# A change to a kernel

A Trainium2 kernel in raw Bass. Each change is traced through the code before it is run; then its result is given, and at the end why.

## The inputs

From the reference program:

~~~python
kernel_name = 'mk_prb_d1_jaxref_r4_8826d1'
_drawn_inputs = setup_inputs
def setup_inputs(seed: int=0):
    np.random.seed(seed)
    _w = jnp.asarray
    def _L0_attn_setup():
        import jax, jax.numpy as jnp
        import numpy as np
        DT_RANK = 64
        D_STATE = 16
        DIM_INNER = 256
        IN_FEATURES = 256
        def _combine(c1, c2):
            a1, b1 = c1
            a2, b2 = c2
            return (a1 * a2, a2 * b1 + b2)
        key = jax.random.key(seed)
        ks = jax.random.split(key, 4)
        B, L = (4, 512)
        x = jax.random.normal(ks[0], (B, L, IN_FEATURES), dtype=jnp.float32)
        W_deltaBC = jax.random.normal(ks[1], (DT_RANK + 2 * D_STATE, IN_FEATURES), dtype=jnp.float32) / np.sqrt(IN_FEATURES)
        W_dt = jax.random.normal(ks[2], (DIM_INNER, DT_RANK), dtype=jnp.float32) / np.sqrt(DT_RANK)
        b_dt = jax.random.normal(ks[3], (DIM_INNER,), dtype=jnp.float32) * 0.01
        A_log = jnp.log(jnp.tile(jnp.arange(1, D_STATE + 1, dtype=jnp.float32), (DIM_INNER, 1)))
        D_param = jnp.ones((DIM_INNER,), dtype=jnp.float32)
        return {'x': x, 'W_deltaBC': W_deltaBC, 'W_dt': W_dt, 'b_dt': b_dt, 'A_log': A_log, 'D_param': D_param}
    _L0_attn_in = _L0_attn_setup()
    def _L0_ffn_setup():
        import jax, jax.numpy as jnp
        import numpy as np
        B, S, H, E, K, F = (4, 512, 256, 8, 128, 1024)
        key = jax.random.key(seed)
        k0, k1, k2, k3 = jax.random.split(key, 4)
        sc = lambda d: 1.0 / np.sqrt(d).astype(np.float32)
        return {'x': jax.random.normal(k0, (B, S, H), jnp.float32), 'Wg': jax.random.normal(k1, (E, H), jnp.float32) * sc(H), 'W1': jax.random.normal(k2, (E, H, F), jnp.float32) * sc(H), 'b1': jnp.zeros((E, F), jnp.float32), 'W2': jax.random.normal(k3, (E, F, H), jnp.float32) * sc(F), 'b2': jnp.zeros((E, H), jnp.float32)}
    _L0_ffn_in = _L0_ffn_setup()
    _d = {'L0_attn_x': _L0_attn_in['x'], 'L0_attn_W_deltaBC': _L0_attn_in['W_deltaBC'], 'L0_attn_W_dt': _L0_attn_in['W_dt'], 'L0_attn_b_dt': _L0_attn_in['b_dt'], 'L0_attn_A_log': _L0_attn_in['A_log'], 'L0_attn_D_param': _L0_attn_in['D_param'], 'L0_ffn_Wg': _L0_ffn_in['Wg'], 'L0_ffn_W1': _L0_ffn_in['W1'], 'L0_ffn_b1': _L0_ffn_in['b1'], 'L0_ffn_W2': _L0_ffn_in['W2'], 'L0_ffn_b2': _L0_ffn_in['b2']}
    _x0 = _d['L0_attn_x']
    _d['L0_attn_x'] = jax.random.normal(jax.random.fold_in(jax.random.key(seed), 1), (32, 512, 256), dtype=_x0.dtype)
    del _x0
    return _d
def setup_inputs(seed=0):
    import zlib
    import numpy as np
    out = dict(_drawn_inputs(seed))
    spreads = {'L0_attn_D_param': (1.0, 0.2), 'L0_ffn_b1': (0.0, 0.8), 'L0_ffn_b2': (0.0, 0.764)}
    factors = {'L0_attn_b_dt': 8.0}
    for name, (base, spread) in spreads.items():
        noise = np.random.default_rng([zlib.crc32(name.encode()), seed]).standard_normal(out[name].shape)
        drawn = base * np.exp(spread * noise) if base else spread * noise
        out[name] = jnp.asarray(drawn.astype(out[name].dtype))
    for name, factor in factors.items():
        out[name] = (out[name] * factor).astype(out[name].dtype)
    return out
~~~

## The kernel

This version passes the check below. Parts that the changes do not touch are left out, as marked.

~~~python
import numpy as np
import concourse.bass as bass
from concourse import mybir
from contextlib import ExitStack
F32 = mybir.dt.float32
BF16 = mybir.dt.bfloat16
F32R = mybir.dt.float32r
U32 = mybir.dt.uint32
I32 = mybir.dt.int32
ALU = mybir.AluOpType
ACT = mybir.ActivationFunctionType
AX = mybir.AxisListType
P = 128
NB, T, D = 32, 512, 256
R, N = 64, 16
E, K, F = 8, 128, 1024
TC, HC, FC = T // P, D // P, F // P
BC = R + 2 * N
HALF = NB // 2
UB = 2
UT = UB * K
SLOTS = 4
STEPS = N // SLOTS
BODY = 4
BU = BODY * SLOTS
NJ = NB // BODY
NU = NB * SLOTS
LATE = 6
EPS = 1e-5
GATE = 4
ROWS = 2 * GATE
EARLY = tuple(range(HALF + ROWS + 2, NB + 3)) + (NB + 4, NB + 6)
LEAD = len(EARLY)
def wait(eng, sem, value):
    if not (isinstance(value, int) and value <= 0):
        eng.wait_ge(sem, value)
def there(index, count):
    return not isinstance(index, int) or 0 <= index < count
def build(nc, x, wdbc, wdt, bdt, alog, dpar, wg, w1, b1, w2, b2, out):
    ctx = ExitStack()
    with ctx:
        def sb(name, shape, dt=F32):
            return ctx.enter_context(nc.sbuf_tensor(name, shape, dt))
        def bank(name):
            return ctx.enter_context(nc.psum_tensor(name, [P, 512], F32))
        def sem(name):
            return ctx.enter_context(nc.semaphore(name))
        xn_rows = nc.dram_tensor("xn_rows", [NB * T, D], F32, kind="Internal").ap()
        xn_cols = nc.dram_tensor("xn_cols", [NB, P, HC, T], F32, kind="Internal").ap()
# ... lines 50 to 55 left out
        ident = sb("ident", [P, P])
        pick = sb("pick", [3 * 2 * N, 2 * N], BF16)
        ones3 = sb("ones3", [3, P], BF16)
        neg_half = sb("neg_half", [P, TC])
        wdbc_sb = sb("wdbc_sb", [P, HC, BC])
        wdt_sb = sb("wdt_sb", [R, D])
        wdt_hi = sb("wdt_hi", [R, D], F32R)
        wdt_lo = sb("wdt_lo", [R, D], F32R)
        bdt_sb = sb("bdt_sb", [P, HC])
        a_sb = sb("a_sb", [P, HC, N])
        dpar_sb = sb("dpar_sb", [P, HC])
        wg_sb = sb("wg_sb", [P, HC, E])
        b1_all = sb("b1_all", [P, 2, E * FC])
        b1_st = sb("b1_st", [P, 2, FC])
# ... lines 70 to 77 left out
        skip = sb("skip", [P, HC, T])
        state = sb("state", [P, 2, HC, T])
        prod = sb("prod", [P, 4, HC, T])
        ysum = sb("ysum", [P, 2, HC, T])
        zabs = sb("zabs", [P, HC, T])
        yrow = sb("yrow", [P, TC, D])
        low_hi = sb("low_hi", [R, T], F32R)
        low_lo = sb("low_lo", [R, T], F32R)
        bc_hi = sb("bc_hi", [P, T], BF16)
        bc_mid = sb("bc_mid", [P, T], BF16)
        bc_rest = sb("bc_rest", [P, T])
        bcs = sb("bcs", [3 * 2 * N, 2, T], BF16)
        ex = sb("ex", [P, 2, UB, D])
        ext = sb("ext", [P, 2, HC, UT])
        hid = sb("hid", [P, 2, FC, UT])
        og = sb("og", [P, 2, UB, D])
        idx_all = sb("idx_all", [P, 2 * P], U32)
# ... lines 95 to 102 left out
        at = [0]
        def small(*shape):
            n = int(np.prod(shape))
            at[0] += n
            t = hflat[:, at[0] - n:at[0]]
            return t.rearrange("p (a b) -> p a b", a=shape[0]) if len(shape) == 2 else t.rearrange(
                "p (a b c) -> p a b c", a=shape[0], b=shape[1])
# ... lines 110 to 124 left out
        bank_o = bank("bank_o")
        bank_t = bank("bank_t")
        bank_x = ctx.enter_context(nc.psum_tensor("bank_x", [P, HC * T], F32))
        bank_l = [bank("bank_l0"), bank("bank_l1")]
# ... lines 129 to 133 left out
        row_made = sem("row_made")
        consts_set = sem("consts_set")
        zero_set = sem("zero_set")
        wide_set = sem("wide_set")
        a_exp = sem("a_exp")
        a_made = sem("a_made")
        wdt_split = sem("wdt_split")
        b2_step = sem("b2_step")
        b2_moved = sem("b2_moved")
        x_in = [sem(f"x_in{i}") for i in range(4)]
        resid_out = [sem(f"resid_out{i}") for i in range(2)]
        rows_out = [sem(f"rows_out{i}") for i in range(4)]
        cols_out = [sem(f"cols_out{i}") for i in range(2)]
# ... lines 147 to 165 left out
        picks = sem("picks")
        picks_tr = sem("picks_tr")
        picks_done = sem("picks_done")
        xnt_in = [sem(f"xnt_in{i}") for i in range(2)]
        bc_proj = sem("bc_proj")
        hi_done = sem("hi_done")
        low_hi_done = sem("low_hi_done")
        low_lo_done = sem("low_lo_done")
        rest_done = sem("rest_done")
        mid_done = sem("mid_done")
        lo_done = sem("lo_done")
        hi_moved = sem("hi_moved")
        mid_moved = sem("mid_moved")
        z_done = sem("z_done")
        z_taken = sem("z_taken")
        sp_step = sem("sp_step")
        delta_done = sem("delta_done")
        du_done = sem("du_done")
        skip_done = sem("skip_done")
        decay_done = sem("decay_done")
        b_ready = sem("b_ready")
        c_ready = sem("c_ready")
        bx_done = sem("bx_done")
        scan_done = sem("scan_done")
# ... lines 190 to 198 left out
        idx_staged = sem("idx_staged")
# ... lines 200 to 207 left out
        turn = {name: sem(f"turn_{name}") for name in ("sp", "pool", "dve", "pe")}
        def both(emit, count):
            def run(eng):
                emit(0)
                with eng.Fori(1, count - 1) as i:
                    emit(i)
                emit(count - 1)
                emit(count)
            return run
        def through(emit, count):
            for j in range(count + 1):
                emit(j)
        block = ctx.enter_context(nc.Block())
        @block.sync
        def _(sp):
            def held(sem, value):
                wait(sp, sem, value)
                if not isinstance(value, int):
                    sp.sem_inc(turn["sp"], 1)
            def load_w1(e, par, free):
                held(up_done, free)
                sp.dma_start(w1_sb[:, par], w1_tiles[e]).then_inc(w1_in[par], 16)
            def load_w2(e, par, free):
                held(down_done, free)
                sp.dma_start(w2_sb[:, par], w2_tiles[e]).then_inc(w2_in[par], 16)
            def rows(q):
                for r in range(ROWS):
                    b = q * ROWS + r
                    if isinstance(q, int) and b == HALF + ROWS:
                        load_w1(0, 0, 0)
                    if there(b, NB):
                        held(xn_done, q * ROWS + r - 3)
                        sp.dma_start(xin[:, r % 4], x_tiles[b]).then_inc(x_in[r % 4], 16)
                    if there(b - 4, NB):
                        held(xnt_done, b * 2 - 6)
                        sp.dma_start(xn_cols[b - 4], xtr[:, r % 2]).then_inc(cols_out[r % 2], 16)
            both(rows, NB // ROWS)(sp)
            held(b2_step, 5)
            for row, part in enumerate((b2_hi, b2_mid, b2_lo)):
                sp.dma_start(b2_all[row:row + 1, :].rearrange("p (e d) -> p e d", e=E), part).then_inc(b2_moved, 16)
            load_w2(0, 0, 0)
            for r in range(2):
                held(cols_out[r], 16 * NB // 2)
            for b in range(2):
                sp.dma_start(xnt[:, b], xn_cols[b]).then_inc(xnt_in[b], 16)
            def residual(part):
                rows = slice(part * UB, part * UB + UB)
                sp.dma_start(out[rows], x[rows]).then_inc(resid_out[part * UB // HALF], 16)
            for part in range(4):
                residual(part)
            def move_parts(nb, par, used):
                held(hi_done, nb)
                held(c_ready, used)
                sp.dma_start(bcs[0:32, par], bc_hi[64:96, :]).then_inc(hi_moved, 16)
                held(mid_done, nb)
                sp.dma_start(bcs[32:64, par], bc_mid[64:96, :]).then_inc(mid_moved, 16)
            move_parts(1, 0, 0)
            for part in range(4, HALF // UB):
                residual(part)
            def main(j):
                for m in range(BODY):
                    b = j * BODY + m
                    if not there(b, NB):
                        continue
                    if there(b + 2, NB):
                        held(du_done, b + 1)
                        held(skip_done, b + 1)
                        held(bc_proj, b + 1)
                        sp.dma_start(xnt[:, m % 2], xn_cols[b + 2]).then_inc(xnt_in[m % 2], 16)
                    if m == 0:
                        load_w1((j * 2 + 1) % E, 1, j * BU * 4)
# ... lines 279 to 293 left out
        def _(pool):
            nc.gpsimd.memset(ident[:], 0.0).then_inc(ident_made, 1)
            nc.gpsimd.memset(neg_half[:], -0.5).then_inc(consts_set, 1)
            pool.wait_ge(ident_made, 1)
            nc.gpsimd.affine_select(out=ident[:], in_=ident[:], compare_op=ALU.not_equal, fill=1.0, base=0,
                                    pattern=[[-1, P]], channel_multiplier=1).then_inc(ident_made, 1)
            nc.gpsimd.iota(row_i[:, 0:1], pattern=[[0, 1]], base=0, channel_multiplier=1).then_inc(row_made, 1)
            nc.gpsimd.memset(pick[:], 0.0).then_inc(pick_made, 1)
            for part in range(3):
                pool.wait_ge(pick_made, part + 1)
                nc.gpsimd.affine_select(out=pick[:], in_=pick[:], compare_op=ALU.not_equal, fill=1.0,
                                        base=-32 * part, pattern=[[-1, 2 * N]],
                                        channel_multiplier=1).then_inc(pick_made, 1)
            def rows(q):
                for r in range(ROWS):
                    b = q * ROWS + r
                    if there(b, NB):
                        pool.wait_ge(vare_done, b + 1)
                        wait(pool, xn_done, b - 3)
                        nc.gpsimd.tensor_tensor(rstd[:, r % 4], vare[:, r % 4], neg_half[:], ALU.pow).then_inc(rstd_done, 1)
                    if there(b - 2, NB):
                        pool.wait_ge(xn_done, b - 1)
                        pool.dma_start(xn_tiles[b - 2], xno[:, (r - 2) % 4]).then_inc(rows_out[(r - 2) % 4], 16)
            both(rows, NB // ROWS)(pool)
            for r in range(4):
                pool.wait_ge(rows_out[r], 16 * NB // 4)
            def stage_idx(m, col):
                nc.gpsimd.tensor_copy(idx_st[:, m], idx_all[:, bass.ds(col, 8)]).then_inc(idx_staged, 1)
            def gather(k, sl, m, passes, ga_free):
                wait(pool, ex_tr, ga_free)
                pool.wait_ge(idx_staged, passes)
                pool.sem_inc(turn["pool"], 1)
                for i in range(UB):
                    pool.indirect_dma_start(
                        out=ex[:, k % 2, i], out_offset=None, in_=xn_rows,
                        in_offset=bass.IndirectOffsetOnAxis(ap=idx_st[:, m, 2 * sl + i:2 * sl + i + 1], axis=0),
                    ).then_inc(gathered[k % 2], 16)
            def take_delta(nb, par):
                pool.wait_ge(sp_step, nb * 2)
                nc.gpsimd.tensor_tensor(delta[:, par], delta[:, par], zabs[:], ALU.add).then_inc(delta_done, 1)
            def take_du(nb, par, loaded):
                pool.wait_ge(delta_done, nb)
                pool.wait_ge(xnt_in[par], loaded)
                nc.gpsimd.tensor_tensor(du[:, par], delta[:, par], xnt[:, par], ALU.mult).then_inc(du_done, 1)
            pool.wait_ge(picks_done, 2)
            stage_idx(0, 0)
            gather(0, 0, 0, 1, 0)
            gather(1, 1, 0, 1, 0)
            def main(j):
                for k in range(BU):
                    m, sl = k // SLOTS, k % SLOTS
# ... lines 345 to 349 left out
                    for i in range(STEPS):
                        n = sl * STEPS + i
                        s = b * N + n
                        if there(b, NB):
# ... lines 354 to 358 left out
                            else:
                                pool.wait_ge(sum_done, s)
                                first = ysum[:, m % 2]
                            nc.gpsimd.tensor_tensor(ysum[:, m % 2], first, prod[:, i], ALU.add).then_inc(sum_done, 1)
                        if sl == 3 and i == 0 and there(b, NB) and there(b + 1, NB):
                            take_delta(b + 2, (m + 1) % 2)
                            wait(pool, bx_done, b * N)
                            take_du(b + 2, (m + 1) % 2, (j * 2 + (m + 1) // 2 + 1) * 16)
                        if i == 0:
                            if sl == 2 and there(b + 1, NB):
                                wait(pool, scattered, u * 32 - 64 * 2)
                                stage_idx((m + 1) % BODY, b * 8 + 8)
                            if there(u + 2, NU):
                                nm = ((k + 2) // SLOTS) % BODY
                                gather(k, (sl + 2) % SLOTS, nm, b + (2 if sl >= 2 else 1), u + 1)
# ... lines 374 to 395 left out
        def _(act):
            for dst, src in ((wg_sb[:], wg.rearrange("(c p) e -> p c e", p=P)), (a_sb[:], alog), (b2_f, b2),
                             (wdbc_sb[:], wdbc.rearrange("(c p) m -> p c m", p=P)), (wdt_sb[:], wdt),
                             (bdt_sb[:], bdt), (dpar_sb[:], dpar)):
                act.dma_start(dst, src).then_inc(params_in, 16)
            for half in range(2):
                act.dma_start(b1_all[:, half], b1).then_inc(b1_in, 16)
            def rows(q):
                for r in range(ROWS):
                    b = q * ROWS + r
                    g, gq = q * 2 + r // GATE, r // GATE % 2
                    if isinstance(q, int) and b == 5:
                        act.wait_ge(params_in, 16 * 7)
                        nc.scalar.activation(a_sb[:], a_sb[:], ACT.Exp).then_inc(a_exp, 1)
                        nc.scalar.copy(wdt_hi[:], wdt_sb[:]).then_inc(wdt_split, 1)
                    if isinstance(q, int) and b == HALF + ROWS + 1:
                        act.wait_ge(probs_tr, 1)
                        nc.scalar.copy(work[:, 0], bank_b[:]).then_inc(work_in, 1)
                    if there(b - 1, NB):
                        i4 = (r - 1) % 4
                        act.wait_ge(shift_done, b)
# ... lines 417 to 422 left out
                    if there(b - 2, NB):
# ... lines 424 to 427 left out
                        for hc in range(HC):
                            nc.scalar.copy(xtr[:, par, hc], tr_banks[2 * par + hc][:, 0:T]).then_inc(xnt_done, 1)
                    if r % GATE == 1 and there(g - 2, NB // GATE):
                        act.wait_ge(lsh_done, g - 1)
                        nc.scalar.activation(lexp[:, gq], lsh[:, gq], ACT.Exp).then_inc(lexp_done, 1)
            both(rows, NB // ROWS)(act)
            def take_bc(nb):
                act.wait_ge(bc_proj, nb)
                wait(act, hi_moved, nb * 16 - 16)
                nc.scalar.copy(bc_hi[64:96, :], bank_t[64:96, :]).then_inc(hi_done, 1)
                wait(act, z_done, nb * 2 - 2)
                nc.scalar.copy(low_hi[:], bank_t[0:R, :]).then_inc(low_hi_done, 1)
            def take_yrow(half, taken, added):
                act.wait_ge(y_tr, taken)
                wait(act, y_added, added)
                nc.scalar.copy(yrow[:, 2 * half:2 * half + 2], bank_t[:].rearrange("p (c d) -> p c d", c=2)).then_inc(yrow_done, 1)
            def take_mid(nb):
                act.wait_ge(rest_done, nb)
                wait(act, mid_moved, nb * 16 - 16)
                wait(act, lo_done, nb - 1)
                nc.scalar.copy(bc_mid[64:96, :], bc_rest[64:96, :]).then_inc(mid_done, 1)
            def take_z(nb, par, dt):
                act.wait_ge(z_done, nb * 2 - 1 + dt)
                wait(act, delta_done, nb - 1)
                wait(act, du_done, nb - 2)
                wait(act, decay_done, (nb - 2) * 2 * N)
                nc.scalar.activation(zabs[:, dt], bank_t[:], ACT.Abs, bias=bdt_sb[:, dt:dt + 1]).then_inc(z_taken, 1)
                nc.scalar.activation(delta[:, par, dt], bank_t[:], ACT.Relu, bias=bdt_sb[:, dt:dt + 1]).then_inc(z_taken, 1)
            def softplus_exp(nb):
                act.wait_ge(z_taken, nb * 4)
                nc.scalar.activation(zabs[:], zabs[:], ACT.Exp, scale=-1.0).then_inc(sp_step, 1)
            def softplus_ln(nb):
                act.wait_ge(sp_step, nb * 2 - 1)
                nc.scalar.activation(zabs[:], zabs[:], ACT.Ln, bias=1.0).then_inc(sp_step, 1)
            def skip_term(par, loaded, used):
                act.wait_ge(xnt_in[par], loaded)
                wait(act, sum_done, used)
                for dt in range(HC):
                    i = nc.scalar.activation(skip[:, dt], xnt[:, par, dt], ACT.Copy, scale=dpar_sb[:, dt:dt + 1])
                i.then_inc(skip_done, 1)
            def decays(par, dpar_, sl, free, nb):
                act.wait_ge(delta_done, nb)
                wait(act, scan_done, free)
                for i in range(STEPS):
                    n = sl * STEPS + i
                    for dt in range(HC):
                        nc.scalar.activation(decay[:, par, i, dt, 1:T], delta[:, dpar_, dt, 1:T], ACT.Exp,
                                             scale=a_sb[:, dt, n:n + 1]).then_inc(decay_done, 1)
            def gelus(u, j, k, e2, pair):
                if pair == 0:
                    act.wait_ge(staged, j * 4 + 2 * e2 + 2)
                    wait(act, down_done, u - 1)
                act.wait_ge(up_done, u * 4 + pair + 1)
                for f in (2 * pair, 2 * pair + 1):
                    nc.scalar.activation(hid[:, k % 2, f], bank_l[pair % 2][:, (f % 2) * UT:(f % 2 + 1) * UT],
                                         ACT.Gelu_apprx_tanh, bias=b1_st[:, e2, f:f + 1]).then_inc(gelu_done, 1)
            def take_ext(k, nu, used):
                act.wait_ge(ex_tr, nu)
                wait(act, up_done, used)
                nc.scalar.copy(ext[:, k % 2], bank_t[:].rearrange("p (c t) -> p c t", c=HC)).then_inc(ext_done, 1)
            act.wait_ge(probs_tr, 2)
            nc.scalar.copy(work[:, 1], bank_l[1][:]).then_inc(work_in, 1)
            act.wait_ge(a_made, 1)
            for par in range(2):
# ... lines 492 to 506 left out
            def main(j):
                for k in range(BU):
# ... lines 509 to 511 left out
                    if k % 8 == 0 and there(u, NU):
                        wait(act, down_done, u - 8)
                        nc.scalar.copy(b1_st[:, e2], b1_all[:, :, :].rearrange("p a f -> p (a f)")[:, bass.ds(j * 2 * FC + e2 * FC, FC)]).then_inc(staged, 1)
                        nc.scalar.copy(b2_st[:, e2], b2_all[:, bass.ds((j * 2 + e2) % E * D, D)]).then_inc(staged, 1)
                    if sl == 0 and there(b, NB):
                        nc.scalar.copy(gate_st[:, m], gate_all[:, bass.ds(b * 8, 8)]).then_inc(gates_staged, 1)
                    if there(u - 2, NU):
                        act.wait_ge(down_done, u - 1)
# ... lines 520 to 556 left out
        def _(dve):
# ... lines 558 to 567 left out
            def top_round(half, t):
                nonlocal ops
                v8, i8, w = vals[:, half, 8 * t:8 * t + 8], idx_u[:, half, 8 * t:8 * t + 8], work[:, half]
                if t:
                    dve.wait_ge(round_op, last[half])
                nc.vector.max(v8, w).then_inc(round_op, 1)
                dve.wait_ge(round_op, ops + 1)
                nc.vector.max_index(i8, v8, w).then_inc(round_op, 1)
                nc.vector.match_replace(w, v8, w, -1.0).then_inc(round_op, 1)
                ops += 3
                last[half] = ops
            def parameters():
                dve.wait_ge(params_in, 16 * 7)
                nc.vector.tensor_copy(b2_hi, b2_f).then_inc(b2_step, 1)
                dve.wait_ge(b2_step, 1)
                nc.vector.tensor_tensor(b2_f, b2_f, b2_hi, ALU.subtract).then_inc(b2_step, 1)
                dve.wait_ge(b2_step, 2)
                nc.vector.tensor_copy(b2_mid, b2_f).then_inc(b2_step, 1)
                dve.wait_ge(b2_step, 3)
                nc.vector.tensor_tensor(b2_f, b2_f, b2_mid, ALU.subtract).then_inc(b2_step, 1)
                dve.wait_ge(b2_step, 4)
                nc.vector.tensor_copy(b2_lo, b2_f).then_inc(b2_step, 1)
# ... lines 590 to 593 left out
            def rows(q):
                for r in range(ROWS):
# ... lines 596 to 616 left out
                    if first:
                        dve.wait_ge(lmax_done, g - 1)
                        nc.vector.tensor_tensor(lsh[:, gq], lg, lmax[:, gq].unsqueeze(2).broadcast_to([P, TC * GATE, E]),
                                                ALU.subtract).then_inc(lsh_done, 1)
                    if second:
                        dve.wait_ge(lnorm, g * 2 - 3)
# ... lines 623 to 642 left out
                    if isinstance(q, int) and b == 2:
                        parameters()
                    if isinstance(q, int) and b in EARLY:
                        dve.wait_ge(work_in, 1)
                        top_round(0, EARLY.index(b))
            both(rows, NB // ROWS)(dve)
            def take_rest(nb):
                dve.wait_ge(hi_done, nb)
                wait(dve, lo_done, nb - 1)
                nc.vector.tensor_tensor(bc_rest[64:96, :], bank_t[64:96, :], bc_hi[64:96, :],
                                        ALU.subtract).then_inc(rest_done, 1)
            def take_low(nb):
                dve.wait_ge(low_hi_done, nb)
                wait(dve, z_done, nb * 2 - 2)
                nc.vector.tensor_tensor(low_lo[:], bank_t[0:R, :], low_hi[:].bitcast(F32),
                                        ALU.subtract).then_inc(low_lo_done, 1)
            def take_lo(nb, par, used):
                dve.wait_ge(mid_done, nb)
                wait(dve, c_ready, used)
                nc.vector.tensor_tensor(bcs[64:96, par], bc_rest[64:96, :], bc_mid[64:96, :],
                                        ALU.subtract).then_inc(lo_done, 1)
            def take_delta(nb, par):
                dve.wait_ge(sp_step, nb * 2)
                nc.vector.tensor_tensor(delta[:, par], delta[:, par], zabs[:], ALU.add).then_inc(delta_done, 1)
            def take_du(nb, par, loaded):
                dve.wait_ge(delta_done, nb)
                dve.wait_ge(xnt_in[par], loaded)
                nc.vector.tensor_tensor(du[:, par], delta[:, par], xnt[:, par], ALU.mult).then_inc(du_done, 1)
            bx = bank_x[:, :].rearrange("p (c t) -> p c t", c=HC)
            def multiply_b(s, par, b):
                dve.wait_ge(b_ready, s + 1)
                dve.wait_ge(du_done, b + 1)
                wait(dve, scan_done, s)
                nc.vector.tensor_tensor(bx, du[:, par], bank_b[:][:, None, :].broadcast_to([P, HC, T]),
                                        ALU.mult).then_inc(bx_done, 1)
            def picks_numbered(half):
                dve.wait_ge(round_op, last[half])
                nc.vector.tensor_scalar(idx_f[:, half], idx_u[:, half], row_f[:, half:half + 1], None,
                                        ALU.add).then_inc(picks, 1)
            def picks_out(half):
                dve.wait_ge(picks_tr, half + 1)
                for dst, part in ((idx_all, 0), (gate_all, 1)):
                    nc.vector.tensor_copy(dst[:, half * P:(half + 1) * P].rearrange("p (e b) -> p b e", e=E),
                                          bank_l[half][:, part * P:(part + 1) * P].rearrange("p (b e) -> p b e", e=E)
                                          ).then_inc(picks_done, 1)
            dve.wait_ge(a_exp, 1)
            nc.vector.tensor_scalar(a_sb[:], a_sb[:], -1.0, None, ALU.mult).then_inc(a_made, 1)
            dve.wait_ge(wdt_split, 1)
            nc.vector.tensor_tensor(wdt_lo[:], wdt_sb[:], wdt_hi[:].bitcast(F32), ALU.subtract).then_inc(wdt_split, 1)
            dve.wait_ge(row_made, 4)
            for r in range(4):
                dve.wait_ge(rows_out[r], 16 * NB // 4)
            dve.wait_ge(xn_tr, NB)
            nc.vector.memset(decay[:, :, :, :, 0:1], 0.0).then_inc(zero_set, 1)
            between = {1: lambda: take_rest(1), 2: lambda: take_low(1), 3: lambda: take_lo(1, 0, 0), 9: lambda: take_delta(1, 0),
                       10: lambda: take_du(1, 0, 16)}
            dve.wait_ge(work_in, 2)
            for t in range(K // 8):
                if LEAD + t < K // 8:
                    top_round(0, LEAD + t)
                if LEAD + t == K // 8:
                    picks_numbered(0)
                if t in between:
                    between[t]()
                top_round(1, t)
                if LEAD + t == K // 8:
# ... lines 709 to 713 left out
            def main(j):
                for k in range(BU):
                    m, sl = k // SLOTS, k % SLOTS
                    u, b = j * BU + k, j * BODY + m
                    if not there(b, NB):
                        continue
                    par = m % 2
                    for i in range(STEPS):
                        n = sl * STEPS + i
                        s = b * N + n
                        if sl == 1 and i == 0 and there(b + 1, NB):
                            take_rest(b + 2)
                        if sl == 1 and i == 1 and there(b + 1, NB):
                            take_low(b + 2)
                        dve.wait_ge(decay_done, s * 2 + 2)
                        dve.wait_ge(bx_done, s + 1)
                        wait(dve, prod_done, s - 1)
                        nc.vector.tensor_tensor_scan(state[:, i % 2].rearrange("p c t -> p (c t)"),
                                                     decay[:, k % 2, i].rearrange("p c t -> p (c t)"), bank_x[:, :], 0.0,
                                                     ALU.mult, ALU.add).then_inc(scan_done, 1)
                        if there(s + 1, NB * N):
                            multiply_b(s + 1, par if n < N - 1 else 1 - par, b if n < N - 1 else b + 1)
                        dve.wait_ge(c_ready, s + 1)
                        wait(dve, sum_done, s - 3)
                        dve.wait_ge(scan_done, s + 1)
                        nc.vector.tensor_tensor(prod[:, i], state[:, i % 2], bank_c[:][:, None, :].broadcast_to([P, HC, T]),
                                                ALU.mult).then_inc(prod_done, 1)
                        if sl == 1 and i == 3 and there(b + 1, NB):
                            take_lo(b + 2, (m + 1) % 2, b * N)
            through(main, NJ)
        @block.tensor
        def _(pe):
            pe.wait_ge(ident_made, 2)
            def probs_lines(half, bank_, groups):
                pe.wait_ge(probs_done, groups)
                for c in range(TC):
                    i = nc.tensor.transpose(bank_[:, c * P:(c + 1) * P],
                                            probs[:, c, half * HALF:(half + 1) * HALF, :].rearrange("p b e -> p (b e)"), ident[:])
                i.then_inc(probs_tr, 1)
            def rows(q):
                for r in range(ROWS):
# ... lines 755 to 766 left out
                    if there(b - 1, NB):
# ... lines 768 to 774 left out
                        for hc in range(HC):
                            i = nc.tensor.matmul(lg[0:GATE * E, :], wg_wide[:, hc * GATE + place], xtr[:, pp, hc],
                                                 start=(place == 0 and hc == 0), stop=(place == GATE - 1 and hc == HC - 1))
                        i.then_inc(logits_done, 1)
                    g = q * 2 + r // GATE
                    if r % GATE == 1 and there(g - 1, NB // GATE):
# ... lines 781 to 783 left out
                        for c in range(TC):
                            i = nc.tensor.transpose(bank_t[:, c * GATE * E:(c + 1) * GATE * E], lgt[:, c * P:(c + 1) * P],
                                                    ident[0:GATE * E, 0:GATE * E])
                        i.then_inc(lg_tr, 1)
            both(rows, NB // ROWS)(pe)
            def project(nb, par, loaded):
                pe.wait_ge(xnt_in[par], loaded)
                for hc in range(HC):
                    i = nc.tensor.matmul(bank_t[0:BC, :], wdbc_sb[:, hc], xnt[:, par, hc],
                                         start=(hc == 0), stop=(hc == HC - 1))
                i.then_inc(bc_proj, 1)
            def expand(nb, dt):
                pe.wait_ge(low_hi_done, nb)
                pe.wait_ge(low_lo_done, nb)
                cols = slice(dt * P, (dt + 1) * P)
                nc.tensor.matmul(bank_t[:], wdt_hi[:, cols], low_hi[:], start=True, stop=False)
                nc.tensor.matmul(bank_t[:], wdt_hi[:, cols], low_lo[:], start=False, stop=False)
                nc.tensor.matmul(bank_t[:], wdt_lo[:, cols], low_hi[:], start=False, stop=True).then_inc(z_done, 1)
            def chosen_columns(k, count, taken):
                pe.wait_ge(gathered[k % 2], count)
                wait(pe, ext_done, taken)
                for i in range(UB):
                    for hc in range(HC):
                        o = nc.tensor.transpose(bank_t[:, hc * UT + i * K:hc * UT + (i + 1) * K],
                                                ex[:, k % 2, i, hc * P:(hc + 1) * P], ident[:])
                o.then_inc(ex_tr, 1)
            def y_rows(par, half):
                for c in (2 * half, 2 * half + 1):
                    for dt in range(HC):
                        o = nc.tensor.transpose(bank_t[:, (c % 2) * D + dt * P:(c % 2) * D + (dt + 1) * P],
                                                ysum[:, par, dt, c * P:(c + 1) * P], ident[:])
                o.then_inc(y_tr, 1)
            def spread_b(s, n, par):
                wait(pe, bx_done, s)
                nc.tensor.matmul(bank_b[:], pick[:, n:n + 1].broadcast_to([3 * 2 * N, P]), bcs[:, par],
                                 start=True, stop=True).then_inc(b_ready, 1)
            def stack_whole(b):
                pe.wait_ge(hi_moved, b * 16 + 16)
                pe.wait_ge(mid_moved, b * 16 + 16)
                pe.wait_ge(lo_done, b + 1)
            pe.wait_ge(pick_made, 4)
            pe.wait_ge(consts_set, 2)
            probs_lines(1, bank_l[1], NB // GATE)
            project(1, 0, 16)
            pe.wait_ge(hi_done, 1)
            pe.wait_ge(rest_done, 1)
            pe.wait_ge(wdt_split, 2)
            expand(1, 0)
            pe.wait_ge(z_taken, 2)
            expand(1, 1)
            pe.wait_ge(work_in, 2)
            def picks_lines(half):
                pe.wait_ge(picks, half + 1)
                nc.tensor.transpose(bank_l[half][:, 0:P], idx_f[:, half], ident[:])
                nc.tensor.transpose(bank_l[half][:, P:2 * P], vals[:, half], ident[:]).then_inc(picks_tr, 1)
            picks_lines(0)
            stack_whole(0)
# ... lines 841 to 844 left out
            def main(j):
                for k in range(BU):
# ... lines 847 to 849 left out
                    for q in range(2 * STEPS):
                        s = u * STEPS + q // 2
                        n = sl * STEPS + q // 2
                        if there(b, NB):
# ... lines 854 to 857 left out
                            if q % 2 == 1:
                                wait(pe, prod_done, s)
                                nc.tensor.matmul(bank_c[:], pick[:, N + n:N + n + 1].broadcast_to([3 * 2 * N, P]),
                                                 bcs[:, m % 2], start=True, stop=True).then_inc(c_ready, 1)
                        if q == 0 and sl == 2 and there(b, NB) and there(b + 1, NB):
                            pe.wait_ge(z_taken, b * 4 + 6)
                            expand(b + 2, 1)
                        if q == 0 and sl == 3 and there(b - 1, NB):
                            pe.wait_ge(sum_done, b * N)
                            y_rows((m - 1) % 2, 0)
                        if q == 3 and there(u + 1, NU):
                            if sl == 1 and there(b + 1, NB):
                                pe.wait_ge(low_lo_done, b + 2)
                                pe.wait_ge(rest_done, b + 2)
                            if sl == 2 and there(b + 1, NB):
                                pe.wait_ge(z_taken, b * 4 + 8)
                            if sl == 3 and there(b - 1, NB):
                                pe.wait_ge(yrow_done, b * 2 - 1)
                            if sl == 0 and there(b - 2, NB):
                                pe.wait_ge(yrow_done, b * 2 - 2)
# ... lines 878 to 923 left out
_NAMES = ["x", "wdbc", "wdt", "bdt", "alog", "dpar", "wg", "w1", "b1", "w2", "b2"]
def kernel(**inputs):
# ... lines 926 to 943 left out
    for name in _NAMES:
        a = np.ascontiguousarray(laid[name])
        arrays[f"in_{name}"] = a
        args.append(nc.dram_tensor(f"in_{name}", a.shape, mybir.dt.from_np(a.dtype), kind="ExternalInput").ap())
    out = nc.dram_tensor("out_0", (NB, T, D), F32, kind="ExternalOutput").ap()
# ... lines 949 to 952 left out
~~~

## The check

Each version is built for the chip and then run in the instruction-level simulator with its race detector on. The run must end, and the outputs must be finite and agree with the reference within bounds. A version can fail by a data race, a semaphore race, a deadlock, NaN or inf, wrong values, a read of memory that it has not written, or a refusal by the build. The simulator fills memory that was never written with NaN and refuses most reads of bytes that still belong to an earlier tile.

## Change 1, to the kernel above

~~~diff
--- before.py
+++ after.py
@@ -59,8 +59,6 @@
         neg_half = sb("neg_half", [P, TC])
         wdbc_sb = sb("wdbc_sb", [P, HC, BC])
         wdt_sb = sb("wdt_sb", [R, D])
-        wdt_hi = sb("wdt_hi", [R, D], F32R)
-        wdt_lo = sb("wdt_lo", [R, D], F32R)
         bdt_sb = sb("bdt_sb", [P, HC])
         a_sb = sb("a_sb", [P, HC, N])
         dpar_sb = sb("dpar_sb", [P, HC])
@@ -81,10 +79,10 @@
         ysum = sb("ysum", [P, 2, HC, T])
         zabs = sb("zabs", [P, HC, T])
         yrow = sb("yrow", [P, TC, D])
-        low_hi = sb("low_hi", [R, T], F32R)
-        low_lo = sb("low_lo", [R, T], F32R)
+        bc_all = sb("bc_all", [BC, T])
         bc_hi = sb("bc_hi", [P, T], BF16)
         bc_mid = sb("bc_mid", [P, T], BF16)
+        bc_lo = sb("bc_lo", [P, T], BF16)
         bc_rest = sb("bc_rest", [P, T])
         bcs = sb("bcs", [3 * 2 * N, 2, T], BF16)
         ex = sb("ex", [P, 2, UB, D])
@@ -137,7 +135,6 @@
         wide_set = sem("wide_set")
         a_exp = sem("a_exp")
         a_made = sem("a_made")
-        wdt_split = sem("wdt_split")
         b2_step = sem("b2_step")
         b2_moved = sem("b2_moved")
         x_in = [sem(f"x_in{i}") for i in range(4)]
@@ -169,12 +166,12 @@
         xnt_in = [sem(f"xnt_in{i}") for i in range(2)]
         bc_proj = sem("bc_proj")
         hi_done = sem("hi_done")
-        low_hi_done = sem("low_hi_done")
-        low_lo_done = sem("low_lo_done")
+        all_done = sem("all_done")
         rest_done = sem("rest_done")
         mid_done = sem("mid_done")
         lo_done = sem("lo_done")
         hi_moved = sem("hi_moved")
+        lo_moved = sem("lo_moved")
         mid_moved = sem("mid_moved")
         z_done = sem("z_done")
         z_taken = sem("z_taken")
@@ -261,6 +258,8 @@
                 sp.dma_start(bcs[0:32, par], bc_hi[64:96, :]).then_inc(hi_moved, 16)
                 held(mid_done, nb)
                 sp.dma_start(bcs[32:64, par], bc_mid[64:96, :]).then_inc(mid_moved, 16)
+                held(lo_done, nb)
+                sp.dma_start(bcs[64:96, par], bc_lo[64:96, :]).then_inc(lo_moved, 16)
             move_parts(1, 0, 0)
             for part in range(4, HALF // UB):
                 residual(part)
@@ -317,6 +316,15 @@
             both(rows, NB // ROWS)(pool)
             for r in range(4):
                 pool.wait_ge(rows_out[r], 16 * NB // 4)
+            def take_rest(nb):
+                pool.wait_ge(all_done, nb)
+                pool.wait_ge(hi_done, nb)
+                wait(pool, lo_done, nb - 1)
+                nc.gpsimd.tensor_tensor(bc_rest[0:BC, :], bc_all[:], bc_hi[0:BC, :], ALU.subtract).then_inc(rest_done, 1)
+            def take_lo(nb):
+                pool.wait_ge(mid_done, nb)
+                wait(pool, lo_moved, nb * 16 - 16)
+                nc.gpsimd.tensor_tensor(bc_lo[0:BC, :], bc_rest[0:BC, :], bc_mid[0:BC, :], ALU.subtract).then_inc(lo_done, 1)
             def stage_idx(m, col):
                 nc.gpsimd.tensor_copy(idx_st[:, m], idx_all[:, bass.ds(col, 8)]).then_inc(idx_staged, 1)
             def gather(k, sl, m, passes, ga_free):
@@ -335,6 +343,8 @@
                 pool.wait_ge(delta_done, nb)
                 pool.wait_ge(xnt_in[par], loaded)
                 nc.gpsimd.tensor_tensor(du[:, par], delta[:, par], xnt[:, par], ALU.mult).then_inc(du_done, 1)
+            take_rest(1)
+            take_lo(1)
             pool.wait_ge(picks_done, 2)
             stage_idx(0, 0)
             gather(0, 0, 0, 1, 0)
@@ -364,6 +374,10 @@
                             take_delta(b + 2, (m + 1) % 2)
                             wait(pool, bx_done, b * N)
                             take_du(b + 2, (m + 1) % 2, (j * 2 + (m + 1) // 2 + 1) * 16)
+                        if sl == 1 and i == 0 and there(b, NB) and there(b + 1, NB):
+                            take_rest(b + 2)
+                        if sl == 1 and i == 3 and there(b, NB) and there(b + 1, NB):
+                            take_lo(b + 2)
                         if i == 0:
                             if sl == 2 and there(b + 1, NB):
                                 wait(pool, scattered, u * 32 - 64 * 2)
@@ -407,7 +421,6 @@
                     if isinstance(q, int) and b == 5:
                         act.wait_ge(params_in, 16 * 7)
                         nc.scalar.activation(a_sb[:], a_sb[:], ACT.Exp).then_inc(a_exp, 1)
-                        nc.scalar.copy(wdt_hi[:], wdt_sb[:]).then_inc(wdt_split, 1)
                     if isinstance(q, int) and b == HALF + ROWS + 1:
                         act.wait_ge(probs_tr, 1)
                         nc.scalar.copy(work[:, 0], bank_b[:]).then_inc(work_in, 1)
@@ -433,10 +446,11 @@
             both(rows, NB // ROWS)(act)
             def take_bc(nb):
                 act.wait_ge(bc_proj, nb)
+                wait(act, rest_done, nb - 1)
+                wait(act, z_done, nb * 2 - 2)
+                nc.scalar.copy(bc_all[:], bank_t[0:BC, :]).then_inc(all_done, 1)
                 wait(act, hi_moved, nb * 16 - 16)
-                nc.scalar.copy(bc_hi[64:96, :], bank_t[64:96, :]).then_inc(hi_done, 1)
-                wait(act, z_done, nb * 2 - 2)
-                nc.scalar.copy(low_hi[:], bank_t[0:R, :]).then_inc(low_hi_done, 1)
+                nc.scalar.copy(bc_hi[0:BC, :], bank_t[0:BC, :]).then_inc(hi_done, 1)
             def take_yrow(half, taken, added):
                 act.wait_ge(y_tr, taken)
                 wait(act, y_added, added)
@@ -445,7 +459,7 @@
                 act.wait_ge(rest_done, nb)
                 wait(act, mid_moved, nb * 16 - 16)
                 wait(act, lo_done, nb - 1)
-                nc.scalar.copy(bc_mid[64:96, :], bc_rest[64:96, :]).then_inc(mid_done, 1)
+                nc.scalar.copy(bc_mid[0:BC, :], bc_rest[0:BC, :]).then_inc(mid_done, 1)
             def take_z(nb, par, dt):
                 act.wait_ge(z_done, nb * 2 - 1 + dt)
                 wait(act, delta_done, nb - 1)
@@ -646,21 +660,6 @@
                         dve.wait_ge(work_in, 1)
                         top_round(0, EARLY.index(b))
             both(rows, NB // ROWS)(dve)
-            def take_rest(nb):
-                dve.wait_ge(hi_done, nb)
-                wait(dve, lo_done, nb - 1)
-                nc.vector.tensor_tensor(bc_rest[64:96, :], bank_t[64:96, :], bc_hi[64:96, :],
-                                        ALU.subtract).then_inc(rest_done, 1)
-            def take_low(nb):
-                dve.wait_ge(low_hi_done, nb)
-                wait(dve, z_done, nb * 2 - 2)
-                nc.vector.tensor_tensor(low_lo[:], bank_t[0:R, :], low_hi[:].bitcast(F32),
-                                        ALU.subtract).then_inc(low_lo_done, 1)
-            def take_lo(nb, par, used):
-                dve.wait_ge(mid_done, nb)
-                wait(dve, c_ready, used)
-                nc.vector.tensor_tensor(bcs[64:96, par], bc_rest[64:96, :], bc_mid[64:96, :],
-                                        ALU.subtract).then_inc(lo_done, 1)
             def take_delta(nb, par):
                 dve.wait_ge(sp_step, nb * 2)
                 nc.vector.tensor_tensor(delta[:, par], delta[:, par], zabs[:], ALU.add).then_inc(delta_done, 1)
@@ -687,15 +686,12 @@
                                           ).then_inc(picks_done, 1)
             dve.wait_ge(a_exp, 1)
             nc.vector.tensor_scalar(a_sb[:], a_sb[:], -1.0, None, ALU.mult).then_inc(a_made, 1)
-            dve.wait_ge(wdt_split, 1)
-            nc.vector.tensor_tensor(wdt_lo[:], wdt_sb[:], wdt_hi[:].bitcast(F32), ALU.subtract).then_inc(wdt_split, 1)
             dve.wait_ge(row_made, 4)
             for r in range(4):
                 dve.wait_ge(rows_out[r], 16 * NB // 4)
             dve.wait_ge(xn_tr, NB)
             nc.vector.memset(decay[:, :, :, :, 0:1], 0.0).then_inc(zero_set, 1)
-            between = {1: lambda: take_rest(1), 2: lambda: take_low(1), 3: lambda: take_lo(1, 0, 0), 9: lambda: take_delta(1, 0),
-                       10: lambda: take_du(1, 0, 16)}
+            between = {9: lambda: take_delta(1, 0), 10: lambda: take_du(1, 0, 16)}
             dve.wait_ge(work_in, 2)
             for t in range(K // 8):
                 if LEAD + t < K // 8:
@@ -721,10 +717,6 @@
                     for i in range(STEPS):
                         n = sl * STEPS + i
                         s = b * N + n
-                        if sl == 1 and i == 0 and there(b + 1, NB):
-                            take_rest(b + 2)
-                        if sl == 1 and i == 1 and there(b + 1, NB):
-                            take_low(b + 2)
                         dve.wait_ge(decay_done, s * 2 + 2)
                         dve.wait_ge(bx_done, s + 1)
                         wait(dve, prod_done, s - 1)
@@ -738,8 +730,6 @@
                         dve.wait_ge(scan_done, s + 1)
                         nc.vector.tensor_tensor(prod[:, i], state[:, i % 2], bank_c[:][:, None, :].broadcast_to([P, HC, T]),
                                                 ALU.mult).then_inc(prod_done, 1)
-                        if sl == 1 and i == 3 and there(b + 1, NB):
-                            take_lo(b + 2, (m + 1) % 2, b * N)
             through(main, NJ)
         @block.tensor
         def _(pe):
@@ -793,12 +783,9 @@
                                          start=(hc == 0), stop=(hc == HC - 1))
                 i.then_inc(bc_proj, 1)
             def expand(nb, dt):
-                pe.wait_ge(low_hi_done, nb)
-                pe.wait_ge(low_lo_done, nb)
-                cols = slice(dt * P, (dt + 1) * P)
-                nc.tensor.matmul(bank_t[:], wdt_hi[:, cols], low_hi[:], start=True, stop=False)
-                nc.tensor.matmul(bank_t[:], wdt_hi[:, cols], low_lo[:], start=False, stop=False)
-                nc.tensor.matmul(bank_t[:], wdt_lo[:, cols], low_hi[:], start=False, stop=True).then_inc(z_done, 1)
+                pe.wait_ge(all_done, nb)
+                nc.tensor.matmul(bank_t[:], wdt_sb[:, dt * P:(dt + 1) * P], bc_all[0:R, :],
+                                 start=True, stop=True).then_inc(z_done, 1)
             def chosen_columns(k, count, taken):
                 pe.wait_ge(gathered[k % 2], count)
                 wait(pe, ext_done, taken)
@@ -820,14 +807,12 @@
             def stack_whole(b):
                 pe.wait_ge(hi_moved, b * 16 + 16)
                 pe.wait_ge(mid_moved, b * 16 + 16)
-                pe.wait_ge(lo_done, b + 1)
+                pe.wait_ge(lo_moved, b * 16 + 16)
             pe.wait_ge(pick_made, 4)
             pe.wait_ge(consts_set, 2)
             probs_lines(1, bank_l[1], NB // GATE)
             project(1, 0, 16)
             pe.wait_ge(hi_done, 1)
-            pe.wait_ge(rest_done, 1)
-            pe.wait_ge(wdt_split, 2)
             expand(1, 0)
             pe.wait_ge(z_taken, 2)
             expand(1, 1)
@@ -867,8 +852,8 @@
                             y_rows((m - 1) % 2, 0)
                         if q == 3 and there(u + 1, NU):
                             if sl == 1 and there(b + 1, NB):
-                                pe.wait_ge(low_lo_done, b + 2)
-                                pe.wait_ge(rest_done, b + 2)
+                                pe.wait_ge(all_done, b + 2)
+                                pe.wait_ge(hi_done, b + 2)
                             if sl == 2 and there(b + 1, NB):
                                 pe.wait_ge(z_taken, b * 4 + 8)
                             if sl == 3 and there(b - 1, NB):
~~~

### Trace

1. Hunks in order.
   - `wdt_hi`, `wdt_lo`, `low_hi`, `low_lo` go. `bc_all` [96, 512] F32 and `bc_lo` [128, 512] BF16 come.
   - Semaphores `wdt_split`, `low_hi_done`, `low_lo_done` go. `all_done` and `lo_moved` come.
   - SP's `move_parts` gains a third DMA, `bc_lo[64:96]` to `bcs[64:96, par]`.
   - `take_rest` and `take_lo` move from the vector engine to Pool, in the prologue and at slot 1 (i = 0 and i = 3).
   - ACT's `take_bc` copies `bank_t[0:96]` twice, to `bc_all` and `bc_hi`. `take_mid` covers rows 0:96. The `wdt_hi` copy goes.
   - The vector engine loses `take_rest`, `take_low`, `take_lo`, the `wdt_lo` subtraction and three entries of `between`.
   - PE's `expand` becomes one F32 matmul from `wdt_sb` and `bc_all[0:R]`. `stack_whole` waits on `lo_moved`. The prologue drops two waits, and the q == 3 guard changes.

2. Space and operands. Per partition 1024+1024+2048+2048 = 6144 bytes leave and 2048+1024 = 3072 arrive, so SBUF use shrinks. Pool's new operands are `bc_all`, `bc_hi`, `bc_rest`, `bc_mid` and `bc_lo`, all SBUF. The Trainium skill's PSUM page bars GpSimd from PSUM, and the copy to `bc_all` keeps it away. `wdt_sb[:, dt*P:(dt+1)*P]` is [64, 128] and `bc_all[0:R]` is [64, 512], both F32 starting at partition 0. The output [128, 512] F32 fills one bank. `project` already multiplies F32 operands.

3. Who fills `wdt_sb` before PE reads it? PE used to wait `wdt_split` 2, which lay behind `params_in`. Now `expand(1, 0)` waits `all_done` 1. ACT increments that in `take_bc(1)`, after its own `act.wait_ge(params_in, 16 * 7)` at b == 5, and all seven parameter loads count there. The order reaches PE through ACT, so the weights have landed.

4. Is `bank_t` overwritten while ACT still reads it? `take_bc` increments `all_done` after the first copy and `hi_done` after the second, while `expand` alone waits only `all_done`. In the prologue `pe.wait_ge(hi_done, 1)` stands before `expand(1, 0)`. In main at slot 1, q == 3 waits `all_done` and `hi_done` at b + 2. The vector engine's reads are gone, so `rest_done` and `low_lo_done` no longer guard this bank. The main call of `expand(b+2, 0)` is in omitted lines. The old `expand` did not wait `rest_done` either, although the vector read of rows 64:96 had to end first; the q == 3 guard now carries `hi_done`.

5. Reuse of `bc_all`. Its readers are Pool's `take_rest(nb-1)` and both expands of nb-1. `take_bc(nb)` waits `rest_done` nb-1 and `z_done` 2nb-2 before writing. For nb = 1 both values are zero. For nb = 2 they are 1 and 2, for nb = 17 they are 16 and 32, and for nb = 32 they are 31 and 62. That covers both readers.

6. Reuse of the three parts.
   - `bc_hi`: the DMA of nb-1 is behind `hi_moved` 16nb-16, and Pool's read is behind `rest_done` nb-1.
   - `bc_rest`: Pool waits `lo_done` nb-1. That take had waited `mid_done` nb-1, so ACT's read is over too.
   - `bc_mid`: ACT waits `mid_moved` and `lo_done` nb-1.
   - `bc_lo`: Pool waits `lo_moved` 16nb-16.
   - Inside one nb, `take_lo` reads `bc_rest` after `mid_done` nb, which follows `rest_done` nb. Both Pool instructions use partitions 0:96 row for row, so no Q7 core reads another's rows.

7. Does the new DMA overwrite `bcs[64:96, par]` too early? The removed vector version waited `c_ready` b*N itself. Now SP's `held(c_ready, used)` stands before the transfers of `move_parts`, and the lo transfer is issued later by the same sequencer. The main call with its `used` value is omitted, but that value already has to protect `bcs[0:32, par]` and `bcs[32:64, par]`, which the same matmuls read. PE reads the new rows only after `lo_moved` b*16+16 in `stack_whole`, and b = 0 needs 16.

8. Can increments of `lo_moved` mix? The lo DMA for nb follows `lo_done` nb, whose Pool instruction waited 16(nb-1). Each transfer has thus fully landed before the next is issued, and one is in flight at a time.

9. Prologue for a cycle. Pool, after `rows_out`, waits `all_done` 1 and `hi_done` 1, then `mid_done` 1, then `picks_done` 2. ACT's `take_bc(1)` needs `bc_proj` 1. PE gives it after `probs_lines(1, ...)` and `project(1, 0, 16)`, whose `xnt_in` comes from SP before `move_parts(1, 0, 0)`. `take_mid(1)` needs `rest_done` 1 from Pool, which waits on nothing later. The vector engine now waits directly for none of the parts; its wait for `sp_step` 2 at t = 9 is fed by the expands. The ACT call order is omitted; no edge runs back to Pool's pick staging.

10. Main, b = 0, slot 1, for a cycle. Pool sums s = 4, then waits `hi_done` 2. That sum needs the product of s = 4, hence `c_ready` 5, which PE issues at q = 1, before its wait at q = 3. `take_bc(2)` waits `rest_done` 1 and `z_done` 2, both long met. Pool's gather for u + 2 = 3 follows `take_rest(2)`, but PE at u = 1 needs only the gather for unit 2, issued one trip earlier. At i = 3 Pool waits `mid_done` 2, which the vector engine awaited at the same place before. For b = 15 the same arithmetic holds with nb = 17. At b = 30 nb is 32, and at b = 31 `there(b + 1, NB)` skips.

11. Could ACT hold decays that the s = 4 sum needs behind `take_mid`? The old subtraction preceded the scan of s = 4, whereas the new one follows its product and sum. ACT's main order is omitted. `decay` has two unit slots by `k % 2`, which allows unit u to be filled before trip u, but the printed lines do not prove it. SP likewise now waits `lo_done` after `mid_done`, with any loads behind it unseen. These remain possible stalls, unproved.

12. Values. `rest = all - hi` and `lo = rest - mid` are the old subtractions on the same rows 64:96. The extra rows 0:64 are written by `bc_all` and `bc_hi` before they are read and are never moved. `bcs` keeps the order hi, mid, lo. `expand` now uses full F32 operands in place of three split products.

13. No fault follows from the printed lines. The riskiest new access is ACT's second read of `bank_t` against PE's next write, closed by `pe.wait_ge(hi_done, b + 2)` and in the prologue by `pe.wait_ge(hi_done, 1)`. The remaining doubt is a stall through the omitted ACT or SP order. The forecast is a pass.

Verdict before the run: it passes the check (chance of passing: 80 in 100).

### Result

The version passed the check.

## Why change 1 passed

A near version failed with a data race:

~~~text
RaceCondition: Serialization hazard (Pool instruction with Q7 core 0 reading SBUF partitions 64-79 then Pool instruction with Q7 core 4 reading SBUF partitions 64-79): the earlier instruction is Pool instruction #79 and engine Pool is only synchronized with Pool instructions through #78 when the current instruction issues; two Q7 cores both reading, or both writing, the same 16 SBUF partitions at the same time can corrupt data and hang the Pool engine (seen on trn2 hardware). Make the Pool engine wait for the earlier instruction's completion before it issues the current one.
Earlier instruction:
[cut]
~~~

From that version to this one (the hunks that bear on the fault; 3 others are left out):

~~~diff
--- before.py
+++ after.py
@@ -83,4 +83,5 @@
         bc_hi = sb("bc_hi", [P, T], BF16)
         bc_mid = sb("bc_mid", [P, T], BF16)
+        bc_lo = sb("bc_lo", [P, T], BF16)
         bc_rest = sb("bc_rest", [P, T])
         bcs = sb("bcs", [3 * 2 * N, 2, T], BF16)
@@ -257,4 +259,6 @@
                 held(mid_done, nb)
                 sp.dma_start(bcs[32:64, par], bc_mid[64:96, :]).then_inc(mid_moved, 16)
+                held(lo_done, nb)
+                sp.dma_start(bcs[64:96, par], bc_lo[64:96, :]).then_inc(lo_moved, 16)
             move_parts(1, 0, 0)
             for part in range(4, HALF // UB):
@@ -317,11 +321,9 @@
                 pool.wait_ge(hi_done, nb)
                 wait(pool, lo_done, nb - 1)
-                nc.gpsimd.tensor_tensor(bc_rest[64:96, :], bc_all[64:96, :], bc_hi[64:96, :],
-                                        ALU.subtract).then_inc(rest_done, 1)
-            def take_lo(nb, par, used):
+                nc.gpsimd.tensor_tensor(bc_rest[0:BC, :], bc_all[:], bc_hi[0:BC, :], ALU.subtract).then_inc(rest_done, 1)
+            def take_lo(nb):
                 pool.wait_ge(mid_done, nb)
-                wait(pool, c_ready, used)
-                nc.gpsimd.tensor_tensor(bcs[64:96, par], bc_rest[64:96, :], bc_mid[64:96, :],
-                                        ALU.subtract).then_inc(lo_done, 1)
+                wait(pool, lo_moved, nb * 16 - 16)
+                nc.gpsimd.tensor_tensor(bc_lo[0:BC, :], bc_rest[0:BC, :], bc_mid[0:BC, :], ALU.subtract).then_inc(lo_done, 1)
             def stage_idx(m, col):
                 nc.gpsimd.tensor_copy(idx_st[:, m], idx_all[:, bass.ds(col, 8)]).then_inc(idx_staged, 1)
@@ -343,5 +345,5 @@
                 nc.gpsimd.tensor_tensor(du[:, par], delta[:, par], xnt[:, par], ALU.mult).then_inc(du_done, 1)
             take_rest(1)
-            take_lo(1, 0, 0)
+            take_lo(1)
             pool.wait_ge(picks_done, 2)
             stage_idx(0, 0)
@@ -449,5 +451,5 @@
                 nc.scalar.copy(bc_all[:], bank_t[0:BC, :]).then_inc(all_done, 1)
                 wait(act, hi_moved, nb * 16 - 16)
-                nc.scalar.copy(bc_hi[64:96, :], bank_t[64:96, :]).then_inc(hi_done, 1)
+                nc.scalar.copy(bc_hi[0:BC, :], bank_t[0:BC, :]).then_inc(hi_done, 1)
             def take_yrow(half, taken, added):
                 act.wait_ge(y_tr, taken)
@@ -458,5 +460,5 @@
                 wait(act, mid_moved, nb * 16 - 16)
                 wait(act, lo_done, nb - 1)
-                nc.scalar.copy(bc_mid[64:96, :], bc_rest[64:96, :]).then_inc(mid_done, 1)
+                nc.scalar.copy(bc_mid[0:BC, :], bc_rest[0:BC, :]).then_inc(mid_done, 1)
             def take_z(nb, par, dt):
                 act.wait_ge(z_done, nb * 2 - 1 + dt)
~~~

The easiest place to break was the move of `take_rest` and `take_lo` to Pool, among instructions that start at partition 0. The rule comes from the message: two Q7 cores must not both read, or both write, the same 16 partitions at once, and, as the message puts it, the Pool engine is to wait for the earlier instruction's completion before it issues the current one. Cores are counted from the operand's start partition. In the near version `bc_rest[64:96, :]` gave partitions 64-79 to core 0, while an instruction from partition 0 gives them to core 4, which is the printed pair of cores.

The message does not name the instructions. Likely they are `take_lo(1, 0, 0)` and `stage_idx(0, 0)`: only `pool.wait_ge(picks_done, 2)` stands between, and it does not cover the subtraction.

Here both subtractions use `[0:BC]`, so core 4 handles 64-79 in them and in such a neighbour. That start needs more: ACT's copies fill rows 0:64 of `bc_hi` and `bc_mid`, and the low part goes to `bc_lo`, because a result from row 0 placed in `bcs` would overwrite the high and middle parts. The DMA to `bcs[64:96, par]` and `lo_moved` carry it to PE. In the original kernel these subtractions ran on the vector engine, so no Pool instruction read these rows from start 64. The pass is a simulator result; the chip was not run.

The trace in hindsight. The forecast was right. Step 6 came nearest: "Both Pool instructions use partitions 0:96 row for row" is the fact that matters, but it compared the two subtractions only with each other. It did not set them beside `stage_idx` or the `ysum` and `prod` sums, nor ask which core serves 64-79 in each, so the real risk was closed only in part. Steps 4, 7, 9, 10 and 11 leaned on left-out main or prologue order. The pass settles for the simulator the stalls left open in step 11 and the placement of `expand(b+2, 0)` in step 4.

To carry over. When work moves to Pool, compare each operand's start partition with those of neighbouring Pool instructions that no completion wait separates. If a slice is widened to start at 0, check who writes the added rows and what the wider result would overwrite.
